# A change to a kernel

A Trainium2 kernel in Tile for eight cores. Each change is traced through the code before it is run; then its result is given, and at the end why.

## The inputs

From the reference program:

~~~python
kernel_name = 'mk_conv_seq_d1_conv_nchw384_r4_a9dfc2'
~~~

The reference program's inputs, by name, type and shape, before any split over the cores:

~~~text
x: bfloat16 [32, 96, 56, 56]
L0_conv_g1: bfloat16 [96]
L0_conv_b1: bfloat16 [96]
L0_conv_w_qkv: bfloat16 [96, 288]
L0_conv_b_qkv: bfloat16 [288]
L0_conv_w_proj: bfloat16 [96, 96]
L0_conv_b_proj: bfloat16 [96]
L0_conv_g2: bfloat16 [96]
L0_conv_b2: bfloat16 [96]
L0_conv_w_fc1: bfloat16 [96, 192]
L0_conv_b_fc1: bfloat16 [192]
L0_conv_w_fc2: bfloat16 [192, 96]
L0_conv_b_fc2: bfloat16 [96]
~~~

## The kernel

This version passes the check below.

~~~python
import numpy as np
import concourse.bass as bass
import concourse.tile as tile
from concourse import mybir
from concourse.libnrt import (
    PhysicalAddress,
    get_dma_mask_from_physical,
    logical_to_physical_core_id,
)
BF = mybir.dt.bfloat16
F32 = mybir.dt.float32
I32 = mybir.dt.int32
ACT = mybir.ActivationFunctionType
ALU = mybir.AluOpType
N_IMG = 4
C = 96
T = 3136
HP = 1792
BT = 392
PRE = "L0_conv_"
def input_shard_spec():
    return {"x": (("core_a", "core_b", "hbm"), None, None, None)}
def _constants():
    eye = np.eye(128, dtype=np.float32)
    center = np.eye(96, dtype=np.float32) - 1.0 / 96.0
    onehot = np.zeros((96, 7), np.float32)
    onehot[:, 3] = 1.0
    hmask = np.zeros((96, 4), np.float32)
    for p in range(96):
        hmask[p, (p // 8) % 4] = 1.0
    mj = np.zeros((96, 3, 64), np.float32)
    mi = np.zeros((96, 3, 4, 49), np.float32)
    reg = np.zeros((3, 49), np.int64)
    for r in range(7):
        for c in range(7):
            reg[0, r * 7 + c] = int(c >= 4)
            reg[1, r * 7 + c] = int(r >= 4)
            reg[2, r * 7 + c] = 2 * int(r >= 4) + int(c >= 4)
    for g in range(3):
        for t in range(3):
            for k in range(4):
                ind = (reg[t] == k).astype(np.float32)
                if not ind.any():
                    continue
                mj[32 * g + k, t, :49] = -100.0 * (1.0 - ind)
                mi[32 * g + k, t, :, :] = ind[None, :]
    return eye, center, onehot, hmask, mj.reshape(96, -1), mi.reshape(96, -1)
def kernel(tc, ins, outs):
    nc = tc.nc
    x_in = ins["x"]
    out = outs[0]
    P = lambda k: ins[PRE + k]
    stage = nc.dram_tensor("stage_in", [7, N_IMG, 2, C, T // 2], BF)
    from contextlib import ExitStack
    with ExitStack() as es:
        es.enter_context(nc.allow_low_precision(reason="bf16 activations"))
        const = es.enter_context(tc.tile_pool(name="const", bufs=1))
        sb = es.enter_context(tc.tile_pool(name="sb", bufs=2))
        dr = es.enter_context(tc.tile_pool(name="dr", bufs=2, space=bass.MemoryType.DRAM))
        psS = es.enter_context(tc.tile_pool(name="psS", bufs=2, space=bass.MemoryType.PSUM))
        psM = es.enter_context(tc.tile_pool(name="psM", bufs=4, space=bass.MemoryType.PSUM))
        def mm_psum(parts=128, cols=512, dt=F32):
            return psM.tile([parts, cols], dt, name="mm", tag="mm")
        xn = []
        for n in range(N_IMG):
            t = sb.tile([C, 56, 56], BF, name="xn")
            nc.sync.dma_start(out=t[:, 0:53, :], in_=x_in[n, :, 3:56, :])
            nc.sync.dma_start(out=t[:, 53:56, :], in_=x_in[n, :, 0:3, :])
            xn.append(t)
        eye, center, onehot, hmask, mj, mi = _constants()
        def const_load(name, arr, dt):
            src = nc.inline_tensor(arr, name=name + "_src")
            t = const.tile(list(arr.shape), dt, name=name)
            nc.gpsimd.dma_start(t[:], src[:])
            return t
        identb = const_load("identb", eye, BF)
        centf = const_load("centf", center, F32)
        oneh = const_load("oneh", onehot, BF)
        hm = const_load("hm", hmask, F32)
        mjt = const_load("mjt", mj, BF)
        mit = const_load("mit", mi, BF)
        def col_load(key, lo, hi):
            t16 = const.tile([hi - lo, 1], BF, name=f"{key}{lo}_h")
            nc.scalar.dma_start(out=t16[:], in_=P(key)[lo:hi].rearrange("(c o) -> c o", o=1))
            t = const.tile([hi - lo, 1], F32, name=f"{key}{lo}_f")
            nc.vector.tensor_copy(out=t[:], in_=t16[:])
            return t16, t
        wqkv_b = const.tile([C, 288], BF, name="wqkv_b")
        nc.scalar.dma_start(out=wqkv_b[:], in_=P("w_qkv")[:, :])
        wp = const.tile([C, C], BF, name="wp")
        nc.scalar.dma_start(out=wp[:], in_=P("w_proj")[:, :])
        w1_b = const.tile([C, 192], BF, name="w1_b")
        nc.scalar.dma_start(out=w1_b[:], in_=P("w_fc1")[:, :])
        w2a = const.tile([128, C], BF, name="w2a")
        nc.scalar.dma_start(out=w2a[:], in_=P("w_fc2")[0:128, :])
        w2b = const.tile([128, 2, C], BF, name="w2b")
        nc.vector.memset(w2b[:], 0.0)
        nc.scalar.dma_start(out=w2b[0:64, 0, :], in_=P("w_fc2")[128:192, :])
        nc.scalar.dma_start(out=w2b[64:128, 1, :], in_=P("w_fc2")[128:192, :])
        g1h, g1 = col_load("g1", 0, 96)
        b1h, b1 = col_load("b1", 0, 96)
        g2h, g2 = col_load("g2", 0, 96)
        b2h, b2 = col_load("b2", 0, 96)
        _, bq = col_load("b_qkv", 0, 96)
        _, bk = col_load("b_qkv", 96, 192)
        _, bv = col_load("b_qkv", 192, 288)
        _, bp = col_load("b_proj", 0, 96)
        _, bf1a = col_load("b_fc1", 0, 128)
        bf1b16 = const.tile([128, 1], BF, name="bf1b16")
        for h in range(2):
            nc.scalar.dma_start(out=bf1b16[64 * h:64 * h + 64, :],
                                in_=P("b_fc1")[128:192].rearrange("(c o) -> c o", o=1))
        _, bf2 = col_load("b_fc2", 0, 96)
        epsc = const.tile([128, 1], F32, name="epsc")
        nc.vector.memset(epsc[:], 1e-5)
        wgf = const.tile([C, 288], F32, name="wgf")
        nc.vector.tensor_scalar(out=wgf[:], in0=wqkv_b[:], scalar1=g1[:], scalar2=None, op0=ALU.mult)
        ps = mm_psum()
        nc.tensor.matmul(ps[0:96, 0:288], lhsT=centf[:], rhs=wgf[:], start=True, stop=True)
        wq = const.tile([C, 96], BF, name="wq")
        nc.vector.tensor_scalar(out=wq[:], in0=ps[0:96, 0:96], scalar1=8 ** -0.5, scalar2=None, op0=ALU.mult)
        wkv = const.tile([C, 192], BF, name="wkv")
        nc.vector.tensor_copy(out=wkv[:], in_=ps[0:96, 96:288])
        w1f = const.tile([C, 192], F32, name="w1f")
        nc.vector.tensor_scalar(out=w1f[:], in0=w1_b[:], scalar1=g2[:], scalar2=None, op0=ALU.mult)
        ps = mm_psum()
        nc.tensor.matmul(ps[0:96, 0:192], lhsT=centf[:], rhs=w1f[:], start=True, stop=True)
        w1 = const.tile([C, 192], BF, name="w1")
        nc.vector.tensor_copy(out=w1[:], in_=ps[0:96, 0:192])
        ps = mm_psum()
        for i in range(3):
            nc.tensor.matmul(ps[0:96, 2 * i:2 * i + 1], lhsT=wqkv_b[:, 96 * i:96 * i + 96], rhs=b1h[:],
                             start=True, stop=True)
        nc.tensor.matmul(ps[0:128, 8:9], lhsT=w1_b[:, 0:128], rhs=b2h[:], start=True, stop=True)
        nc.tensor.matmul(ps[0:64, 10:11], lhsT=w1_b[:, 128:192], rhs=b2h[:], start=True, stop=True)
        nc.tensor.matmul(ps[64:128, 10:11], lhsT=w1_b[:, 128:192], rhs=b2h[:], start=True, stop=True)
        qb = const.tile([C, 1], F32, name="qb")
        nc.vector.tensor_scalar(out=qb[:], in0=ps[0:96, 0:1], scalar1=bq[:], scalar2=8 ** -0.5,
                                op0=ALU.add, op1=ALU.mult)
        kb = const.tile([C, 1], F32, name="kb")
        nc.vector.tensor_scalar(out=kb[:], in0=ps[0:96, 2:3], scalar1=bk[:], scalar2=None, op0=ALU.add)
        vb = const.tile([C, 1], F32, name="vb")
        nc.vector.tensor_scalar(out=vb[:], in0=ps[0:96, 4:5], scalar1=bv[:], scalar2=None, op0=ALU.add)
        fb1a = const.tile([128, 1], F32, name="fb1a")
        nc.vector.tensor_scalar(out=fb1a[:], in0=ps[:, 8:9], scalar1=bf1a[:], scalar2=None, op0=ALU.add)
        fb1b = const.tile([128, 1], F32, name="fb1b")
        nc.vector.tensor_tensor(out=fb1b[:], in0=ps[:, 10:11], in1=bf1b16[:], op=ALU.add)
        wpf = const.tile([C, C], F32, name="wpf")
        nc.vector.tensor_copy(out=wpf[:], in_=wp[:])
        ps = mm_psum()
        nc.tensor.matmul(ps[0:96, 0:1], lhsT=wpf[:], rhs=vb[:], start=True, stop=True)
        pb = const.tile([C, 1], F32, name="pb")
        nc.vector.tensor_scalar(out=pb[:], in0=ps[0:96, 0:1], scalar1=bp[:], scalar2=None, op0=ALU.add)
        NB = 3
        kpads, vbds, pts = [], [], []
        for i in range(NB):
            t = const.tile([C, 8, 64], BF, name=f"kpad{i}")
            nc.gpsimd.memset(t[:], 0.0)
            kpads.append(t)
            t = const.tile([128, 4, 2, 12, 9], BF, name=f"vbd{i}")
            nc.gpsimd.memset(t[:], 0.0)
            nc.gpsimd.memset(t[0:49, :, 0, :, 8:9], 1.0)
            nc.gpsimd.memset(t[64:113, :, 1, :, 8:9], 1.0)
            vbds.append(t)
        NPT = 6
        for i in range(NPT):
            t = const.tile([128, 4 * 196 + 16], BF, name=f"pt{i}")
            nc.gpsimd.memset(t[:, 784:800], 1.0)
            pts.append(t)
        xss = []
        for i in range(2):
            t = const.tile([C, T + 16], BF, name=f"xs{i}")
            nc.gpsimd.memset(t[:, T:T + 16], 0.0)
            xss.append(t)
        def padded(name, num):
            ts = []
            for i in range(num):
                t = const.tile([C, 2, HP], BF, name=f"{name}{i}")
                nc.gpsimd.memset(t[:, :, 1568:HP], 0.0)
                ts.append(t)
            return ts
        xwp = padded("xw", 3)
        fp = padded("f", 2)
        xs2s = [const.tile([C, T], BF, name=f"xs2_{i}") for i in range(2)]
        qbds = []
        for i in range(2):
            t = const.tile([C, 4, T], BF, name=f"qbd{i}")
            (nc.vector if i == 0 else nc.gpsimd).memset(t[:], 0.0)
            qbds.append(t)
        ones = const.tile([C, 1], BF, name="ones")
        nc.vector.memset(ones[:], 1.0)
        def layernorm(src, dst, halves):
            nh = len(halves)
            nc_ = 14 * nh
            h0 = halves[0]
            x2 = sb.tile([C, nh, HP], BF, name=f"x2{nh}", bufs=3 - nh)
            for k in range(nh):
                nc.vector.tensor_tensor(out=x2[:, k], in0=src[:, h0 + k], in1=src[:, h0 + k], op=ALU.mult)
                yield
            st = mm_psum()
            for part, sv in enumerate((src[:, h0:h0 + nh], x2[:])):
                for k in range(nh):
                    v = sv[:, k].rearrange("p (a c) -> p c a", c=14)
                    for c in range(14):
                        col = part * nc_ + k * 14 + c
                        nc.tensor.matmul(st[:, col:col + 1], lhsT=v[:, c, :], rhs=ones[:], start=True, stop=True)
            ms = sb.tile([128, 56], F32, name="ms")
            nc.vector.tensor_scalar(out=ms[:, 0:2 * nc_], in0=st[:, 0:2 * nc_], scalar1=1.0 / 96, scalar2=None,
                                    op0=ALU.mult)
            yield
            var = sb.tile([128, 28], F32, name="var")[:, 0:nc_]
            sq = sb.tile([128, 28], F32, name="sq")[:, 0:nc_]
            y = sb.tile([128, 28], F32, name="y")[:, 0:nc_]
            r = sb.tile([128, 28], BF, name="rr")[:, 0:nc_]
            nc.vector.tensor_tensor(out=sq, in0=ms[:, 0:nc_], in1=ms[:, 0:nc_], op=ALU.mult)
            nc.vector.tensor_tensor(out=var, in0=ms[:, nc_:2 * nc_], in1=sq, op=ALU.subtract)
            nc.vector.tensor_scalar(out=var, in0=var, scalar1=0.0, scalar2=1e-5, op0=ALU.max, op1=ALU.add)
            nc.vector.tensor_scalar(out=y.bitcast(I32), in0=var.bitcast(I32), scalar1=1, scalar2=None,
                                    op0=ALU.logical_shift_right)
            nc.vector.tensor_scalar(out=y.bitcast(I32), in0=y.bitcast(I32), scalar1=-1.0,
                                    scalar2=float(0x5F3759DF), op0=ALU.mult, op1=ALU.add)
            for it in range(3):
                nc.vector.tensor_tensor(out=sq, in0=y, in1=y, op=ALU.mult)
                nc.vector.scalar_tensor_tensor(out=sq, in0=sq, scalar=-0.5, in1=var, op0=ALU.mult, op1=ALU.mult)
                nc.vector.scalar_tensor_tensor(out=r if it == 2 else y, in0=sq, scalar=1.5, in1=y,
                                               op0=ALU.add, op1=ALU.mult)
            rd = dr.tile([nh, 112, 14], BF, name=f"rd{nh}")
            nc.sync.dma_start(out=rd[:].rearrange("h p c -> p h c"),
                              in_=r[0:112].rearrange("p (h c) -> p h c", h=nh))
            rb = sb.tile([C, nh, 1568], BF, name=f"rb{nh}", bufs=3 - nh)
            nc.sync.dma_start(out=rb[:], in_=rd[:].rearrange("h p c -> (h p c)").partition_broadcast(C))
            yield
            yield
            for k in range(nh):
                q = slice((h0 + k) * 1568, (h0 + k) * 1568 + 1568)
                nc.vector.tensor_tensor(out=dst[:, q], in0=src[:, h0 + k, 0:1568], in1=rb[:, k], op=ALU.mult)
                yield
        def permute(n):
            xw = xwp[n % 3]
            ds = [xw[:, h, 0:1568].rearrange("p (wr wc r c) -> p wr wc r c", wr=4, wc=8, r=7) for h in range(2)]
            s = xn[n][:].rearrange("p (wr r) c -> p wr r c", r=7)
            for wr in range(8):
                o_ = ds[wr // 4][:, wr % 4, 0:7].rearrange("p w r c -> p r w c")
                i_ = s[:, wr, :, 3:52].rearrange("p r (w c) -> p r w c", c=7)
                if n == 0 and wr % 2:
                    nc.vector.tensor_copy(out=o_, in_=i_)
                else:
                    nc.gpsimd.tensor_copy(out=o_, in_=i_)
                if wr % 2:
                    yield
            for h in range(2):
                nc.gpsimd.tensor_copy(out=ds[h][:, :, 7, :, 0:4], in_=s[:, 4 * h:4 * h + 4, :, 52:56])
                nc.gpsimd.tensor_copy(out=ds[h][:, :, 7, :, 4:7], in_=s[:, 4 * h:4 * h + 4, :, 0:3])
            yield
        cnt = {"b": 0, "pt": 0}
        def qproj(n, xs):
            qt = sb.tile([C, T], BF, name="qt", bufs=1)
            for b in range(8):
                ps = mm_psum()
                nc.tensor.matmul(ps[0:96, 0:BT], lhsT=wq[:], rhs=xs[:, b * BT:b * BT + BT], start=True, stop=True)
                nc.scalar.activation(out=qt[:, b * BT:(b + 1) * BT], in_=ps[0:96, 0:BT], func=ACT.Identity,
                                     bias=qb[:])
                if b % 4 == 3:
                    hs = slice((b - 3) * BT, (b + 1) * BT)
                    for r in range(4):
                        for g in range(3):
                            rows = slice(32 * g + 8 * r, 32 * g + 8 * r + 8)
                            nc.sync.dma_start(out=qbds[n % 2][rows, r, hs], in_=qt[rows, hs])
                yield
        WINS = [[(dp * 4 + y), (dp * 4 + 2 + y)] for dp in range(2) for y in range(2)]
        kps, vs, ops, ons, ots, ptg = {}, {}, {}, {}, {}, {}
        def kv(i):
            n, wr = divmod(i, 8)
            xs, t0 = xss[n % 2], wr * BT
            kp, vbd = kpads[i % NB], vbds[i % NB]
            ps = mm_psum()
            nc.tensor.matmul(ps[0:96, 0:BT], lhsT=wkv[:, 0:96], rhs=xs[:, t0:t0 + BT], start=True, stop=True)
            nc.vector.tensor_copy(out=kp[:, :, 0:49], in_=ps[0:96, 0:BT].rearrange("p (w j) -> p w j", j=49))
            ps = mm_psum()
            for pr in range(4):
                for w in range(2):
                    win = WINS[pr][w]
                    nc.tensor.matmul(ps[64 * w:64 * w + 64, 96 * pr:96 * pr + 96],
                                     lhsT=xs[:, t0 + win * 49:t0 + win * 49 + 64], rhs=wkv[:, 96:192],
                                     start=True, stop=True)
            for w in range(2):
                s = slice(64 * w, 64 * w + 49)
                (nc.vector.tensor_copy if w else nc.scalar.copy)(
                    out=vbd[s, :, w, :, 0:8], in_=ps[s, 0:384].rearrange("p (a h d) -> p a h d", a=4, h=12))
        def scores(i, g):
            n, wr = divmod(i, 8)
            qbd, t0, kp = qbds[n % 2], wr * BT, kpads[i % NB]
            S = psS.tile([128, 2, 512], F32, name="S")
            gs = slice(32 * g, 32 * g + 32)
            for pr in range(4):
                for w in range(2):
                    win = WINS[pr][w]
                    o = S[64 * w:64 * w + 64, pr // 2, (pr % 2) * 196:(pr % 2) * 196 + 196]
                    mt = (1 if wr == 7 else -1) if win < 7 else (2 if wr == 7 else 0)
                    nc.tensor.matmul(o, lhsT=kp[gs, win, :], rhs=qbd[gs, :, t0 + win * 49:t0 + win * 49 + 49],
                                     start=True, stop=(mt < 0))
                    if mt >= 0:
                        nc.tensor.matmul(o, lhsT=mjt[gs, mt * 64:mt * 64 + 64],
                                         rhs=mit[gs, mt * 196:mt * 196 + 196], start=False, stop=True)
            pt = pts[(3 * i + g) % NPT]
            nc.scalar.activation(out=pt[:, 0:784].rearrange("p (a c) -> p a c", a=2), in_=S[:, :, 0:392],
                                 func=ACT.Exp)
            ptg[i, g] = pt
        def pv(i, g):
            if g == 0:
                ops[i] = mm_psum()
            ov = ops[i][:, 0:432].rearrange("p (a w h e) -> p a w h e", a=2, w=2, h=12)
            for dp in range(2):
                for h in range(4 * g, 4 * g + 4):
                    for y in range(2):
                        pr = dp * 2 + y
                        c0 = pr * 196 + (h % 4) * 49
                        nc.tensor.matmul(ov[64 * y:64 * y + 64, dp, :, h, :], lhsT=ptg[i, g][:, c0:c0 + 64],
                                         rhs=vbds[i % NB][:, pr, :, h, :], start=True, stop=True)
        def norm(i):
            o2 = ops.pop(i)[:, 0:432].rearrange("p (b e) -> p b e", e=9)
            rs = sb.tile([128, 48], F32, name="rs", bufs=3)
            nc.vector.reciprocal(out=rs[:].rearrange("p (b o) -> p b o", o=1), in_=o2[:, :, 8:9])
            on = sb.tile([128, 4, 96], BF, name="on", bufs=3)
            nc.vector.tensor_tensor(out=on[:].rearrange("p a (h d) -> p (a h) d", d=8), in0=o2[:, :, 0:8],
                                    in1=rs[:].rearrange("p (b o) -> p b o", o=1).to_broadcast([128, 48, 8]),
                                    op=ALU.mult)
            ons[i] = on
        def transp(i):
            pt_ = mm_psum(128, 512, BF)
            on = ons.pop(i)
            for a in range(4):
                nc.tensor.transpose(pt_[0:96, 128 * a:128 * a + 128], on[:, a, :], identb[:])
            ot = sb.tile([C, BT], BF, name="ot", bufs=3)
            nc.scalar.copy(out=ot[:].rearrange("p (w i) -> p w i", i=49),
                           in_=pt_[0:96, :].rearrange("p (w i) -> p w i", i=64)[:, :, 0:49])
            ots[i] = ot
        def proj(i):
            n, wr = divmod(i, 8)
            hs = (wr // 4, slice(wr % 4 * BT, wr % 4 * BT + BT))
            ps = mm_psum()
            nc.tensor.matmul(ps[0:96, 0:BT], lhsT=wp[:], rhs=ots.pop(i)[:], start=True, stop=True)
            nc.vector.scalar_tensor_tensor(out=fp[n % 2][:, hs[0], hs[1]], in0=ps[0:96, 0:BT], scalar=pb[:],
                                           in1=xwp[n % 3][:, hs[0], hs[1]], op0=ALU.add, op1=ALU.add)
        def ln2(n, half):
            yield from layernorm(fp[n % 2], xs2s[n % 2], [half])
        def mlp(n, half):
            f, xs2 = fp[n % 2], xs2s[n % 2]
            ow = sb.tile([C, 28, 56], BF, name="ow")
            h1s, h2s = {}, {}
            def up(bp2):
                t0 = half * 1568 + bp2 * 784
                hb = mm_psum()
                for k in range(2):
                    ha = mm_psum()
                    nc.tensor.matmul(ha[:, 0:BT], lhsT=w1[:, 0:128], rhs=xs2[:, t0 + k * BT:t0 + k * BT + BT],
                                     start=True, stop=True)
                    nc.tensor.matmul(hb[64 * k:64 * k + 64, 0:BT], lhsT=w1[:, 128:192],
                                     rhs=xs2[:, t0 + k * BT:t0 + k * BT + BT], start=True, stop=True)
                    h1 = sb.tile([128, BT], BF, name="h1", bufs=4)
                    nc.scalar.activation(out=h1[:], in_=ha[:, 0:BT], func=ACT.Gelu, bias=fb1a[:])
                    h1s[bp2, k] = h1
                h2 = sb.tile([128, BT], BF, name="h2", bufs=2)
                nc.scalar.activation(out=h2[:], in_=hb[:, 0:BT], func=ACT.Gelu, bias=fb1b[:])
                h2s[bp2] = h2
            def down(bp2):
                for k in range(2):
                    tt = bp2 * 784 + k * BT
                    ps = mm_psum()
                    nc.tensor.matmul(ps[0:96, 0:BT], lhsT=w2a[:], rhs=h1s[bp2, k][:], start=True, stop=False)
                    nc.tensor.matmul(ps[0:96, 0:BT], lhsT=w2b[:, k, :], rhs=h2s[bp2][:], start=False, stop=True)
                    o = sb.tile([C, BT], BF, name="o", bufs=3)
                    nc.vector.scalar_tensor_tensor(out=o[:], in0=ps[0:96, 0:BT], scalar=bf2[:],
                                                   in1=f[:, half, tt:tt + BT], op0=ALU.add, op1=ALU.add)
                    lr = (bp2 * 2 + k) * 7
                    d = ow[:, lr:lr + 7, :]
                    sv = o[:].rearrange("p (w r c) -> p r w c", w=8, r=7)
                    nc.gpsimd.tensor_copy(out=d[:, :, 3:52].rearrange("p r (w c) -> p r w c", c=7),
                                          in_=sv[:, :, 0:7, :])
                    nc.gpsimd.tensor_copy(out=d[:, :, 52:56], in_=sv[:, :, 7, 0:4])
                    nc.gpsimd.tensor_copy(out=d[:, :, 0:3], in_=sv[:, :, 7, 4:7])
            up(0)
            yield
            up(1)
            yield
            down(0)
            yield
            down(1)
            emit_out(n, half, ow)
        groups = [list(range(8))]
        tcc = es.enter_context(tc.collective(replica_groups=groups, shared_outs=[stage[:]], sems=2 * N_IMG))
        def rows_out(imgs, half):
            if half == 0:
                return [((0, 28), (3, 31))]
            return [((0, 25), (31, 56)), ((25, 28), (0, 3))]
        def emit_out(n, half, ow):
            ch = n * 2 + half
            if ow is not None:
                for (a0, a1), (i0, i1) in rows_out(n, half):
                    nc.sync.dma_start(out=out[n, :, i0:i1, :], in_=ow[:, a0:a1, :])
            for arm in tc.SwitchCoreId([mybir.EngineType.Pool, mybir.EngineType.SP], n=256):
                rank = arm.logical % 8
                base = arm.logical - rank
                phys = [logical_to_physical_core_id(base + r, arm.node_id_4) for r in range(8)]
                pa = PhysicalAddress.from_phys(phys[0], node_id=arm.node_id_4)
                if rank:
                    if ow is not None:
                        tcc.remote_dma(stage[rank - 1, n, half], ow[:].rearrange("p a b -> p (a b)"),
                                       remote_sem=tcc.sems[ch], pid=pa.pnc, routing_id=pa.rid,
                                       dma_engine_mask=get_dma_mask_from_physical(phys[rank], phys[0]))
                elif ch > 0:
                    if ch == 1:
                        tcc.wait_entry_barrier(synchronizes=[stage[:]])
                    pn, ph = divmod(ch - 1, 2)
                    inc = sum(bin(get_dma_mask_from_physical(phys[r], phys[0])).count("1") for r in range(1, 8))
                    tcc.wait_inc(tcc.sems[ch - 1], inc, acquire=[stage[:, pn, ph]])
                    for (a0, a1), (i0, i1) in rows_out(pn, ph):
                        dst = out[:, :, i0:i1, :].rearrange("(r m) c a b -> m c r (a b)", m=4)[pn, :, 1:8, :]
                        src = stage[:, pn, ph, :, a0 * 56:a1 * 56].rearrange("r c t -> c r t")
                        nc.sync.dma_start(out=dst, in_=src)
        def prep(n):
            yield from layernorm(xwp[n % 3], xss[n % 2], [0, 1])
            yield from qproj(n, xss[n % 2])
        def drain(g):
            for _ in g:
                pass
        def step(g, k=1):
            for _ in range(k):
                next(g, None)
        NBAND = 8 * N_IMG
        prev_half = []
        def slot(i, extra):
            live = i < NBAND
            if live:
                scores(i, 0)
            if i:
                pv(i - 1, 2)
                norm(i - 1)
            if i + 1 < NBAND:
                kv(i + 1)
            if live:
                scores(i, 1)
            extra()
            if i:
                transp(i - 1)
            if live:
                pv(i, 0)
                scores(i, 2)
            extra()
            if i:
                proj(i - 1)
            if live:
                pv(i, 1)
        with tc.manual_schedule(engines={mybir.EngineType.Activation, mybir.EngineType.PE, mybir.EngineType.DVE}):
            drain(permute(0))
            drain(prep(0))
            drain(permute(1))
            kv(0)
            nxt = iter(())
            lns = iter(())
            for i in range(NBAND + 1):
                n, b = divmod(i, 8)
                if b == 0 and n + 1 < N_IMG:
                    nxt = prep(n + 1)
                if b == 1 and n + 2 < N_IMG:
                    drain(permute(n + 2))
                lns = ln2(n, 0) if b == 5 else ln2(n - 1, 1) if b == 1 and n else lns
                def extra():
                    step(nxt)
                    step(lns)
                slot(i, extra)
                if b == 7 and n < N_IMG:
                    drain(nxt)
                if b == 4 and n:
                    drain(lns)
                    drain(mlp(n - 1, 1))
                if b == 7 and n < N_IMG:
                    drain(lns)
                    drain(mlp(n, 0))
            drain(ln2(N_IMG - 1, 1))
            drain(mlp(N_IMG - 1, 1))
            emit_out(N_IMG, 0, None)
~~~

## The check

Each version is built for the chip and then run in the instruction-level simulator with its race detector on. The run must end, and the outputs must be finite and agree with the reference within bounds. A version can fail by a data race, a semaphore race, a deadlock, NaN or inf, wrong values, a read of memory that it has not written, or a refusal by the build. The simulator fills memory that was never written with NaN and refuses most reads of bytes that still belong to an earlier tile. Tile gives a tile its slot at its first write; tiles of one tag take their slots in the order in which the code first writes them, while other ready work may be reordered; a deadlock over slots is found when the kernel is built. The race detector takes semaphore waits and drains, with what follows from them, as order. Queue order serves between TensorE's matmuls and transposes, except in the row-tile case below; on another engine it does not order a compute instruction's write after an earlier compute instruction's read, whatever the distance. It also counts as data races, when nothing orders them, two engines on one PSUM bank and 32-partition quadrant, reads included; two matmuls from different row tiles of one tiling mode into one bank and quadrant; and two Pool instructions in which different Q7 cores both read or both write the same 16 partitions, the cores being counted from each operand's start partition. A wait on an engine's compute instruction covers its earlier compute instructions. Most reads of SBUF or PSUM bytes last written under another tensor's name are refused, padding included.

## Change 1, to the kernel above

~~~diff
--- before.py
+++ after.py
@@ -27,7 +27,7 @@
     onehot[:, 3] = 1.0
     hmask = np.zeros((96, 4), np.float32)
     for p in range(96):
-        hmask[p, (p // 8) % 4] = 1.0
+        hmask[p, p % 4] = 1.0
     mj = np.zeros((96, 3, 64), np.float32)
     mi = np.zeros((96, 3, 4, 49), np.float32)
     reg = np.zeros((3, 49), np.int64)
@@ -86,7 +86,17 @@
             nc.vector.tensor_copy(out=t[:], in_=t16[:])
             return t16, t
         wqkv_b = const.tile([C, 288], BF, name="wqkv_b")
-        nc.scalar.dma_start(out=wqkv_b[:], in_=P("w_qkv")[:, :])
+        wqkv_n = const.tile([C, 288], BF, name="wqkv_n")
+        nc.scalar.dma_start(out=wqkv_n[:], in_=P("w_qkv")[:, :])
+        bq_n = const.tile([1, 96], BF, name="bq_n")
+        nc.scalar.dma_start(out=bq_n[:], in_=P("b_qkv")[0:96].rearrange("(o c) -> o c", o=1))
+        bq_p = const.tile([1, 96], BF, name="bq_p")
+        one1 = const.tile([1, 1], BF, name="one1")
+        nc.vector.memset(one1[:], 1.0)
+        for o_, i_ in ((wqkv_b[:, 0:96], wqkv_n[:, 0:96]), (wqkv_b[:, 96:192], wqkv_n[:, 96:192]), (bq_p[:], bq_n[:])):
+            nc.vector.tensor_copy(out=o_.rearrange("p (g d r) -> p g d r", g=3, d=8),
+                                  in_=i_.rearrange("p (g r d) -> p g d r", g=3, d=8))
+        nc.vector.tensor_copy(out=wqkv_b[:, 192:288], in_=wqkv_n[:, 192:288])
         wp = const.tile([C, C], BF, name="wp")
         nc.scalar.dma_start(out=wp[:], in_=P("w_proj")[:, :])
         w1_b = const.tile([C, 192], BF, name="w1_b")
@@ -101,8 +111,6 @@
         b1h, b1 = col_load("b1", 0, 96)
         g2h, g2 = col_load("g2", 0, 96)
         b2h, b2 = col_load("b2", 0, 96)
-        _, bq = col_load("b_qkv", 0, 96)
-        _, bk = col_load("b_qkv", 96, 192)
         _, bv = col_load("b_qkv", 192, 288)
         _, bp = col_load("b_proj", 0, 96)
         _, bf1a = col_load("b_fc1", 0, 128)
@@ -128,17 +136,14 @@
         w1 = const.tile([C, 192], BF, name="w1")
         nc.vector.tensor_copy(out=w1[:], in_=ps[0:96, 0:192])
         ps = mm_psum()
-        for i in range(3):
-            nc.tensor.matmul(ps[0:96, 2 * i:2 * i + 1], lhsT=wqkv_b[:, 96 * i:96 * i + 96], rhs=b1h[:],
-                             start=True, stop=True)
+        nc.tensor.matmul(ps[0:96, 0:1], lhsT=wqkv_b[:, 0:96], rhs=b1h[:], start=True, stop=False)
+        nc.tensor.matmul(ps[0:96, 0:1], lhsT=bq_p[:], rhs=one1[:], start=False, stop=True)
+        nc.tensor.matmul(ps[0:96, 4:5], lhsT=wqkv_b[:, 192:288], rhs=b1h[:], start=True, stop=True)
         nc.tensor.matmul(ps[0:128, 8:9], lhsT=w1_b[:, 0:128], rhs=b2h[:], start=True, stop=True)
         nc.tensor.matmul(ps[0:64, 10:11], lhsT=w1_b[:, 128:192], rhs=b2h[:], start=True, stop=True)
         nc.tensor.matmul(ps[64:128, 10:11], lhsT=w1_b[:, 128:192], rhs=b2h[:], start=True, stop=True)
         qb = const.tile([C, 1], F32, name="qb")
-        nc.vector.tensor_scalar(out=qb[:], in0=ps[0:96, 0:1], scalar1=bq[:], scalar2=8 ** -0.5,
-                                op0=ALU.add, op1=ALU.mult)
-        kb = const.tile([C, 1], F32, name="kb")
-        nc.vector.tensor_scalar(out=kb[:], in0=ps[0:96, 2:3], scalar1=bk[:], scalar2=None, op0=ALU.add)
+        nc.vector.tensor_scalar(out=qb[:], in0=ps[0:96, 0:1], scalar1=8 ** -0.5, scalar2=None, op0=ALU.mult)
         vb = const.tile([C, 1], F32, name="vb")
         nc.vector.tensor_scalar(out=vb[:], in0=ps[0:96, 4:5], scalar1=bv[:], scalar2=None, op0=ALU.add)
         fb1a = const.tile([128, 1], F32, name="fb1a")
@@ -185,11 +190,10 @@
         qbds = []
         for i in range(2):
             t = const.tile([C, 4, T], BF, name=f"qbd{i}")
-            (nc.vector if i == 0 else nc.gpsimd).memset(t[:], 0.0)
             qbds.append(t)
         ones = const.tile([C, 1], BF, name="ones")
         nc.vector.memset(ones[:], 1.0)
-        def layernorm(src, dst, halves):
+        def layernorm(src, dst, halves, fast=False):
             nh = len(halves)
             nc_ = 14 * nh
             h0 = halves[0]
@@ -212,18 +216,24 @@
             sq = sb.tile([128, 28], F32, name="sq")[:, 0:nc_]
             y = sb.tile([128, 28], F32, name="y")[:, 0:nc_]
             r = sb.tile([128, 28], BF, name="rr")[:, 0:nc_]
-            nc.vector.tensor_tensor(out=sq, in0=ms[:, 0:nc_], in1=ms[:, 0:nc_], op=ALU.mult)
-            nc.vector.tensor_tensor(out=var, in0=ms[:, nc_:2 * nc_], in1=sq, op=ALU.subtract)
-            nc.vector.tensor_scalar(out=var, in0=var, scalar1=0.0, scalar2=1e-5, op0=ALU.max, op1=ALU.add)
-            nc.vector.tensor_scalar(out=y.bitcast(I32), in0=var.bitcast(I32), scalar1=1, scalar2=None,
-                                    op0=ALU.logical_shift_right)
-            nc.vector.tensor_scalar(out=y.bitcast(I32), in0=y.bitcast(I32), scalar1=-1.0,
-                                    scalar2=float(0x5F3759DF), op0=ALU.mult, op1=ALU.add)
-            for it in range(3):
-                nc.vector.tensor_tensor(out=sq, in0=y, in1=y, op=ALU.mult)
-                nc.vector.scalar_tensor_tensor(out=sq, in0=sq, scalar=-0.5, in1=var, op0=ALU.mult, op1=ALU.mult)
-                nc.vector.scalar_tensor_tensor(out=r if it == 2 else y, in0=sq, scalar=1.5, in1=y,
-                                               op0=ALU.add, op1=ALU.mult)
+            eng = nc.vector if fast else nc.gpsimd
+            eng.tensor_tensor(out=sq, in0=ms[:, 0:nc_], in1=ms[:, 0:nc_], op=ALU.mult)
+            eng.tensor_tensor(out=var, in0=ms[:, nc_:2 * nc_], in1=sq, op=ALU.subtract)
+            eng.tensor_scalar(out=var, in0=var, scalar1=0.0, scalar2=1e-5, op0=ALU.max, op1=ALU.add)
+            eng.tensor_scalar(out=y.bitcast(I32), in0=var.bitcast(I32), scalar1=-0.5,
+                              scalar2=float(0x5F3759DF), op0=ALU.mult, op1=ALU.add)
+            if not fast:
+                eng.tensor_scalar(out=var, in0=var, scalar1=-0.5, scalar2=None, op0=ALU.mult)
+            for it in range(2):
+                o = r if it == 1 else y
+                eng.tensor_tensor(out=sq, in0=y, in1=y, op=ALU.mult)
+                if fast:
+                    eng.scalar_tensor_tensor(out=sq, in0=sq, scalar=-0.5, in1=var, op0=ALU.mult, op1=ALU.mult)
+                    eng.scalar_tensor_tensor(out=o, in0=sq, scalar=1.5, in1=y, op0=ALU.add, op1=ALU.mult)
+                else:
+                    eng.tensor_tensor(out=sq, in0=sq, in1=var, op=ALU.mult)
+                    eng.tensor_scalar(out=sq, in0=sq, scalar1=1.5, scalar2=None, op0=ALU.add)
+                    eng.tensor_tensor(out=o, in0=sq, in1=y, op=ALU.mult)
             rd = dr.tile([nh, 112, 14], BF, name=f"rd{nh}")
             nc.sync.dma_start(out=rd[:].rearrange("h p c -> p h c"),
                               in_=r[0:112].rearrange("p (h c) -> p h c", h=nh))
@@ -260,12 +270,15 @@
                 nc.tensor.matmul(ps[0:96, 0:BT], lhsT=wq[:], rhs=xs[:, b * BT:b * BT + BT], start=True, stop=True)
                 nc.scalar.activation(out=qt[:, b * BT:(b + 1) * BT], in_=ps[0:96, 0:BT], func=ACT.Identity,
                                      bias=qb[:])
-                if b % 4 == 3:
+                cs = slice(b * BT, b * BT + BT)
+                if n == 0:
+                    for r in range(4):
+                        nc.vector.tensor_scalar(out=qbds[0][:, r, cs], in0=qt[:, cs], scalar1=hm[:, r:r + 1],
+                                                scalar2=None, op0=ALU.mult)
+                elif b % 4 == 3:
                     hs = slice((b - 3) * BT, (b + 1) * BT)
                     for r in range(4):
-                        for g in range(3):
-                            rows = slice(32 * g + 8 * r, 32 * g + 8 * r + 8)
-                            nc.sync.dma_start(out=qbds[n % 2][rows, r, hs], in_=qt[rows, hs])
+                        nc.sync.dma_start(out=qbds[n % 2][r::4, r, hs], in_=qt[r::4, hs])
                 yield
         WINS = [[(dp * 4 + y), (dp * 4 + 2 + y)] for dp in range(2) for y in range(2)]
         kps, vs, ops, ons, ots, ptg = {}, {}, {}, {}, {}, {}
@@ -357,10 +370,10 @@
                                      start=True, stop=True)
                     nc.tensor.matmul(hb[64 * k:64 * k + 64, 0:BT], lhsT=w1[:, 128:192],
                                      rhs=xs2[:, t0 + k * BT:t0 + k * BT + BT], start=True, stop=True)
-                    h1 = sb.tile([128, BT], BF, name="h1", bufs=4)
+                    h1 = sb.tile([128, BT], BF, name="h1", bufs=8)
                     nc.scalar.activation(out=h1[:], in_=ha[:, 0:BT], func=ACT.Gelu, bias=fb1a[:])
                     h1s[bp2, k] = h1
-                h2 = sb.tile([128, BT], BF, name="h2", bufs=2)
+                h2 = sb.tile([128, BT], BF, name="h2", bufs=4)
                 nc.scalar.activation(out=h2[:], in_=hb[:, 0:BT], func=ACT.Gelu, bias=fb1b[:])
                 h2s[bp2] = h2
             def down(bp2):
@@ -379,14 +392,7 @@
                                           in_=sv[:, :, 0:7, :])
                     nc.gpsimd.tensor_copy(out=d[:, :, 52:56], in_=sv[:, :, 7, 0:4])
                     nc.gpsimd.tensor_copy(out=d[:, :, 0:3], in_=sv[:, :, 7, 4:7])
-            up(0)
-            yield
-            up(1)
-            yield
-            down(0)
-            yield
-            down(1)
-            emit_out(n, half, ow)
+            return up, down, ow
         groups = [list(range(8))]
         tcc = es.enter_context(tc.collective(replica_groups=groups, shared_outs=[stage[:]], sems=2 * N_IMG))
         def rows_out(imgs, half):
@@ -419,64 +425,84 @@
                         src = stage[:, pn, ph, :, a0 * 56:a1 * 56].rearrange("r c t -> c r t")
                         nc.sync.dma_start(out=dst, in_=src)
         def prep(n):
-            yield from layernorm(xwp[n % 3], xss[n % 2], [0, 1])
+            yield from layernorm(xwp[n % 3], xss[n % 2], [0, 1], fast=(n == 0))
             yield from qproj(n, xss[n % 2])
         def drain(g):
             for _ in g:
                 pass
-        def step(g, k=1):
-            for _ in range(k):
-                next(g, None)
         NBAND = 8 * N_IMG
-        prev_half = []
-        def slot(i, extra):
+        def slot(i, extra, ups):
             live = i < NBAND
+            ups = list(ups)
+            while ups:
+                ups.pop(0)()
             if live:
                 scores(i, 0)
-            if i:
+            if 0 <= i - 1 < NBAND:
                 pv(i - 1, 2)
                 norm(i - 1)
+            if 0 <= i - 2:
+                proj(i - 2)
             if i + 1 < NBAND:
                 kv(i + 1)
             if live:
                 scores(i, 1)
+                pv(i, 0)
             extra()
-            if i:
+            if live:
+                scores(i, 2)
+            if 0 <= i - 1 < NBAND:
                 transp(i - 1)
             if live:
-                pv(i, 0)
-                scores(i, 2)
+                pv(i, 1)
             extra()
-            if i:
-                proj(i - 1)
-            if live:
-                pv(i, 1)
         with tc.manual_schedule(engines={mybir.EngineType.Activation, mybir.EngineType.PE, mybir.EngineType.DVE}):
             drain(permute(0))
-            drain(prep(0))
+            p0 = prep(0)
+            for _ in range(9):
+                next(p0, None)
+            kv(0)
+            p0n = 0
             drain(permute(1))
-            kv(0)
-            nxt = iter(())
-            lns = iter(())
-            for i in range(NBAND + 1):
+            nc.gpsimd.memset(qbds[1][:], 0.0)
+            work = []
+            pending = []
+            def queue(g, start):
+                work.append([start, g])
+            queue(p0, 0)
+            for i in range(NBAND + 2):
                 n, b = divmod(i, 8)
                 if b == 0 and n + 1 < N_IMG:
-                    nxt = prep(n + 1)
-                if b == 1 and n + 2 < N_IMG:
+                    queue(prep(n + 1), i)
+                if b == 2 and n + 2 < N_IMG:
                     drain(permute(n + 2))
-                lns = ln2(n, 0) if b == 5 else ln2(n - 1, 1) if b == 1 and n else lns
+                if b == 6 and n < N_IMG:
+                    queue(ln2(n, 0), i)
+                if b == 2 and 1 <= n < N_IMG:
+                    queue(ln2(n - 1, 1), i)
+                ups = []
+                if b == 1 and n:
+                    blk = ([(n - 2, 1)] if n > 1 else []) + [(n - 1, 0)]
+                    for it in blk:
+                        if it[0] < N_IMG:
+                            up, down, ow = mlp(*it)
+                            ups += [lambda up=up: up(0), lambda up=up: up(1)]
+                            pending += [lambda down=down: down(0),
+                                        lambda down=down, it=it, ow=ow: (down(1), emit_out(*it, ow))]
                 def extra():
-                    step(nxt)
-                    step(lns)
-                slot(i, extra)
-                if b == 7 and n < N_IMG:
-                    drain(nxt)
-                if b == 4 and n:
-                    drain(lns)
-                    drain(mlp(n - 1, 1))
-                if b == 7 and n < N_IMG:
-                    drain(lns)
-                    drain(mlp(n, 0))
+                    for w in list(work):
+                        if w[0] <= i and next(w[1], 1) == 1:
+                            work.remove(w)
+                    if pending:
+                        pending.pop(0)()
+                if ups:
+                    for w in list(work):
+                        pass
+                slot(i, extra, ups)
+            while pending:
+                pending.pop(0)()
             drain(ln2(N_IMG - 1, 1))
-            drain(mlp(N_IMG - 1, 1))
+            up, down, ow = mlp(N_IMG - 1, 1)
+            up(0), up(1), down(0), down(1)
+            emit_out(N_IMG - 1, 1, ow)
             emit_out(N_IMG, 0, None)
~~~

### Trace

1. Hunks in order.
 - `hmask` index becomes `p % 4`.
 - New const tiles `wqkv_n`, `bq_n`, `bq_p`, `one1`; `wqkv_b` is now filled by VectorE copies.
 - `bq`, `bk`, `kb` go; the bias matmuls in one "mm" bank change, with an accumulating K=1 pair at column 0.
 - The `qbds` memsets go.
 - `layernorm` gains `fast`; the rsqrt moves to Pool for n > 0, with two iterations.
 - `qproj` fills `qbds[0]` by masks for n = 0, and otherwise by strided-partition DMAs.
 - `h1` bufs 4→8, `h2` 2→4; `mlp` returns closures.
 - `slot` and the driver are reordered; `proj` lags by two, and a memset of `qbds[1]` is added.

2. Channel order. The copy sends g·32+r·8+d to g·32+d·4+r, so head r sits where `p % 4 == r`. Both q and k columns are permuted, and the contraction in `scores` stays inside `gs`, a 32-row group. V is copied straight by `wqkv_b[:, 192:288]`. The mask rows 32g+k of `mjt`/`mit` contract separately from q and k. Each copy has the partition dim and three free dims. Heads agree with `hmask[p, p % 4]`.

3. Query bias. Is the bias still in q once `bq` is gone? `ps[0:96, 0:1]` gets W^T·b1 with start=True, then `bq_p`^T·1 with start=False. No start=True falls between them in that bank, so the second adds. `one1` is memset; `bq_p` is written by the third copy. Both row positions start at partition 0, and K=96 and K=1 are not two different row tiles of one mode; queue order serves. Later starts at columns 4, 8 and 10 clear bits, not data, as the Trainium skill's PSUM page states. `qb` multiplies the sum by 8^-0.5, equal to before.

4. Key bias. `kb` had no reader: `kv` copies `kp` without a bias. Its removal leaves no dangling name, since `bk` fed only `kb`. Column 2 of the bank is neither written nor read.

5. Unwritten `qbds`? For n = 0 each b writes `qbds[0][:, r, cs]` for r = 0..3, all 96 partitions, and b = 0..7 covers T. Rows outside `p % 4 == r` become zero. For n = 2 the DMA writes only rows `r::4`, and the zeros stay. `qbds[1]` gets `nc.gpsimd.memset(qbds[1][:], 0.0)` before `queue(prep(1))`, and its DMAs follow by tracked dependency. The DMA's partition step is in dim 0 (24 partitions, step 4), the dim from which the Trainium skill's DMA page says partitions are taken. No later dim steps partitions.

6. Are query columns ready in time? `p0` is stepped nine times: layernorm yields 2+1+2+2 = 7, then b = 0, 1. Slot 0 reads band 0 only (`t0 + win * 49`, 49 wide, ends at 392). Its extras give b = 2, 3; slot 1 gives 4, 5; slot 2 gives 6, 7. `kv` reads `xs` up to 64 past a window start, but `xs` is complete after step 7 and its pad is zeroed. `qt` has one buffer: `prep(1)` first writes at its eighth step, slot 3's second extra, after the last read in slot 2. In general `prep(n+1)` takes 15 steps from slot 8n, ending in slot 8n+7 before `scores(8n+8, 0)`; its xs is done in slot 8n+3, ahead of `kv(8n+8)`.

7. Rsqrt. The seed is magic − 0.5·bits computed in fp32; rounding of the bits is tiny against the seed's error. On Pool `var` is scaled by −0.5 only after the seed reads it; then y² · var + 1.5, times y, is the same step. Two iterations bring about 3% to about 5e-6, below bf16. Operands are SBUF tiles (`ms`, `var`, `sq`, `y`, `rr`), all starting at partition 0, so each Q7 core keeps its own 16 partitions. PSUM `st` is read only by `nc.vector`. `scalar_tensor_tensor` is avoided on Pool; the ops issued there are plain `tensor_tensor` and `tensor_scalar`.

8. `ln2` against `proj`. `proj(8n+3)` is in slot 8n+5; `ln2(n, 0)` starts in slot 8n+6 and its fifth step, the `dst` write, falls in slot 8n+8's first extra. The ups for (n, 0) open slot 8n+9. `proj(8n-1)` is in slot 8n+1; `ln2(n-1, 1)` starts in 8n+2. `permute(n+2)` overwrites `xwp[(n-1)%3]` at b = 2, also after that `proj`. All reads precede.

9. Is `fp` overwritten early? `mlp(n-2, 1)` downs run in slot 8n+1's two extras, reading half 1 of `fp[n%2]`. Image n writes half 0 from slot 8n+2 and half 1 from slot 8n+6. `xs2s` half 1 is rewritten only after 8n+10. Good.

10. Slot deadlock. At i = 9 two ups take 4 `h1`, 2 `h2`; at 17, 25, 33 four ups take 8 and 4, exactly the bufs. Previous downs, at most four, drain in two slots, so all slots are free at the next block. For "mm", `ops[i-1]` is held across the ups: `ha`, `hb`, `ha` fill the other three, and each is freed by Gelu alone. Only one `ops` lives at once, because `norm(i-1)` precedes `pv(i, 0)`. `ow` uses two, each emitted after its `down(1)`. `ots` spans one slot under bufs 3. Small layernorm tags have two slots and at most two generators active. Program order is thus feasible on ACT, PE and DVE.

11. Tail. i = 32 does `norm(31)`, `transp(31)`; i = 33 does `proj(31)` and blocks (2,1), (3,0); pending drains, then (3,1). `emit_out` goes ch 0,1,…,7, then 8 with `ow` None; each ch waits `sems[ch-1]`, and ch 1 holds the entry barrier. No channel is skipped.

12. Space. Const: small tiles 8,992; `kpads` 3,072; `vbds` 5,184; `pts` 9,600; `xss` 12,608; `xwp` 21,504; `fp` 14,336; `xs2s` 12,544; `qbds` 50,176; `ones` 32: 138,048 B. sb: `xn` 12,544; x2 14,336; statistics 1,344; rb 12,544; `qt` 6,272; `rs`, `on`, `ot` 5,280; `ow` 6,272; `h1` 6,400; `h2` 3,200; `o` 2,400: 70,592 B. The sum, 208,640 B, is below about 208 KiB.

13. Weighing. No fault was followed to a failure. The riskiest new access is the masked and strided fill of `qbds`; `scalar1=hm[:, r:r + 1]` over all rows and the Pool memset of `qbds[1]` close it. Residual doubt lies in the builder's view of `r::4` DMAs and Pool integer-view `tensor_scalar`. The forecast is a pass.

Verdict before the run: it passes the check (chance of passing: 80 in 100).

### Result

The version passed the check.

## Why change 1 passed

A near version deadlocked:

~~~text
concourse.bass_interp.DeadlockException: Deadlock detected!
Tile h1_3083 (needed by I-3084, InstActivation from kernel.py::371) is waiting for a slot of tag 'h1' (without tag= or offset=, a tile's tag is its name) of pool 'sb' (bufs=4); all of that tag's slots are held by h1_3057, h1_3062, h1_3070, h1_3075.
Tile mm_3093 (needed by I-3094, InstMatmult from kernel.py::366) is waiting for a slot of tag 'mm' (without tag= or offset=, a tile's tag is its name) of pool 'psM' (bufs=4); all of that tag's slots are held by mm_2996, mm_3079, mm_3080, mm_3085.
If the tiles on a line above must be live at the same time, raise bufs= for their tag or give some of them another tag.
[cut]
~~~

From that version to this one (the hunks that bear on the fault; 7 others are left out):

~~~diff
--- before.py
+++ after.py
@@ -368,8 +371,8 @@
                     nc.tensor.matmul(hb[64 * k:64 * k + 64, 0:BT], lhsT=w1[:, 128:192],
                                      rhs=xs2[:, t0 + k * BT:t0 + k * BT + BT], start=True, stop=True)
-                    h1 = sb.tile([128, BT], BF, name="h1", bufs=4)
+                    h1 = sb.tile([128, BT], BF, name="h1", bufs=8)
                     nc.scalar.activation(out=h1[:], in_=ha[:, 0:BT], func=ACT.Gelu, bias=fb1a[:])
                     h1s[bp2, k] = h1
-                h2 = sb.tile([128, BT], BF, name="h2", bufs=2)
+                h2 = sb.tile([128, BT], BF, name="h2", bufs=4)
                 nc.scalar.activation(out=h2[:], in_=hb[:, 0:BT], func=ACT.Gelu, bias=fb1b[:])
                 h2s[bp2] = h2
~~~

The most fragile place is the new burst of `up` calls at the head of `slot`. `down` reads `h1s` and `h2s` only later, when `extra`, or the loop after the last slot, pops `pending`. At i = 9 there are two ups (4 `h1`, 2 `h2`). At i = 17, `blk` holds two items, so four ups take 8 `h1` and 4 `h2` before any `down` that frees them. `bufs=8` and `bufs=4` equal that demand exactly.

The near version kept `bufs=4` for `h1`. Its message shows `h1_3083` waiting while four `h1` tiles hold every slot: likely the fifth `h1`, in the third up at i = 17. PE runs on until `mm_3093`. Likely `mm_2996` is `ops` of the previous band, and the other three are that up's `hb` and two `ha`, which only the blocked Gelus release. The freeing `down` comes later in the order that `manual_schedule` fixes for Activation, PE and DVE, so nothing can advance. Its two `h2` slots were likewise short of four.

The first kernel needed only four and two, since its `mlp` ran both downs before another `mlp` began. The rule comes from the message and code: tiles live together need that many slots. With them, Gelu alone frees `ha` and `hb`, so four `mm` slots suffice. The near build gave no program; nothing reached a chip.

The trace in hindsight. The forecast was right. Step 10 decided it: four ups at 17, 25 and 33 take 8 `h1` and 4 `h2`, "exactly the bufs", and `ops[i-1]` plus `ha`, `hb`, `ha` fill "mm" until Gelu. The near message shows the same picture with four `h1` slots. Recounted: the 15 steps of `prep`, the slots in step 8, and 138,048 + 70,592 = 208,640 B in step 12. Step 1 is too narrow where it says that the rsqrt moves to Pool for n > 0: only `prep(0)` passes `fast`, so both `ln2` calls of image 0 run it on Pool as well. Step 7's argument covers them, so the forecast is not affected. Step 13 left doubt about the `r::4` DMAs and the integer-view `tensor_scalar` on Pool; the pass settles both for the build and simulator, and says nothing of a chip. No step rested on left-out lines.

To carry over. When producers are batched ahead of the consumers that free their tiles, count the tiles of each tag live at the largest batch, not the first, and include the PSUM tiles that a blocked engine would hold.
